# A change to a kernel

A Trainium2 kernel in raw Bass. Each change is traced through the code before it is run; then its result is given, and at the end why.

## The inputs

From the reference program:

~~~python
kernel_name = 'mk_gps_d2_gnn_r8_ede1a0'
~~~

The reference program's inputs, by name, type and shape:

~~~text
x: float32 [384, 1024]
src: int32 [12288]
dst: int32 [12288]
edge_type_5: int32 [12288]
L0_gnn_edge_type_weights: float32 [4]
L0_gnn_wq: float32 [1024, 1024]
L0_gnn_bq: float32 [1024]
L0_gnn_wk: float32 [1024, 1024]
L0_gnn_bk: float32 [1024]
L0_gnn_wv: float32 [1024, 1024]
L0_gnn_bv: float32 [1024]
L0_gnn_wiq: float32 [1024, 1024]
L0_gnn_biq: float32 [1024]
L0_gnn_wik: float32 [1024, 1024]
L0_gnn_bik: float32 [1024]
L0_gnn_wiv: float32 [1024, 1024]
L0_gnn_biv: float32 [1024]
L0_gnn_wo: float32 [1024, 1024]
L0_gnn_bo: float32 [1024]
L0_mix_beta: float32 [16]
L0_mix_Wq: float32 [1024, 1024]
L0_mix_bq: float32 [1024]
L0_mix_Wk: float32 [1024, 1024]
L0_mix_bk: float32 [1024]
L0_mix_Wv: float32 [1024, 1024]
L0_mix_bv: float32 [1024]
L0_mix_Wo: float32 [1024, 1024]
L0_mix_bo: float32 [1024]
L0_ffn_wqkv: float32 [24, 1024]
L0_ffn_w1: float32 [8, 704, 1024]
L0_ffn_w2: float32 [8, 1024, 352]
L1_gnn_W: float32 [1024, 1024]
L1_gnn_a: float32 [1, 2048]
L1_mix_W_Q: float32 [1024, 1024]
L1_mix_W_K: float32 [1024, 1024]
L1_mix_W_V: float32 [1024, 1024]
L1_mix_W_fc: float32 [1024, 1024]
L1_mix_gamma: float32 [1024]
L1_mix_beta: float32 [1024]
L1_ffn_centroids: float32 [8, 1024]
L1_ffn_w1: float32 [8, 1024, 512]
L1_ffn_b1: float32 [8, 512]
L1_ffn_w2: float32 [8, 512, 1024]
L1_ffn_b2: float32 [8, 1024]
L1_ffn_gamma: float32 [8, 1024]
L1_ffn_beta: float32 [8, 1024]
~~~

## The kernel

This version passes the check below. Parts that the changes do not touch are left out, as marked.

~~~python
from contextlib import ExitStack
import numpy as np
import concourse.bass as bass
from concourse import mybir
F32 = mybir.dt.float32
F16 = mybir.dt.float16
BF16 = mybir.dt.bfloat16
I32 = mybir.dt.int32
U32 = mybir.dt.uint32
ALU = mybir.AluOpType
ACT = mybir.ActivationFunctionType
AX = mybir.AxisListType
P = 128
N = 384
NB = N // P
D = 1024
# ... lines 17 to 25 left out
F0 = 352
NE = 8
# ... lines 28 to 34 left out
CH_O = CH_B + 24
# ... lines 36 to 40 left out
LAST = F0 - 2 * P
# ... lines 42 to 46 left out
PAIRS = NE // 2
# ... lines 48 to 61 left out
T_LN3 = T_LN2 + 2 * NB
T_Q = T_LN3 + 2 * NB
T_FE = T_Q + 8
# ... lines 65 to 73 left out
class RouteSems:
    def __init__(self, sem, tag):
# ... lines 76 to 78 left out
        self.slots = sem(tag + "slots")
# ... lines 80 to 85 left out
class PassSems:
    def __init__(self, sem, tag, kind, over):
# ... lines 88 to 97 left out
        self.y_done = sem(tag + "y_done")
# ... lines 99 to 113 left out
def program(nc, x, stream, c32, c16, cols_d, edges_d, erows_d, up0_d, dn0_d, wqkv_d, cent_d,
            bo_g, bo_m, a_lr, gam_d, bet_d, b2_d,
            xs, ys, yo, keys_d, w_lo, w_hi, n_lo, n_hi, out):
    with ExitStack() as ctx:
# ... lines 118 to 122 left out
        xr = sb("xr", [P, NB, D])
        xn = sb("xn", [P, NB, D])
        xnT = sb("xnT", [P, KB, N])
        Y = sb("Y", [P, 6, KB * N])
        G = sb("G", [P, 9216])
# ... lines 128 to 155 left out
        mv = sb("mv", [P, NB, 2])
# ... lines 157 to 160 left out
        rstd = sb("rstd", [P, NB])
# ... lines 162 to 168 left out
        bank = [ctx.enter_context(nc.psum_tensor(f"bank{i}", [P, 512], F32)) for i in range(8)]
# ... lines 170 to 179 left out
        iota = k16[:, 0:384]
        id16 = k16[:, 384:512]
        id384 = k16[:, 512:640]
        token = k16[:, 640:643]
# ... lines 184 to 190 stand in the diff
            return Y[:, s, :].rearrange("p (k n) -> p k n", k=KB)
        def YN(s):
            return Y[:, s, :].rearrange("p (b d) -> p b d", b=NB)
# ... lines 194 to 201 left out
        dn_last = sem("dn_last")
        xs_stored = sem("xs_stored")
        back_in = [sem(f"back_in{b}") for b in range(NB)]
        R0, R1 = RouteSems(sem, "r0_"), RouteSems(sem, "r1_")
        M0, M1s = PassSems(sem, "m0_", 0, False), PassSems(sem, "m1_", 1, False)
        O0, O1 = PassSems(sem, "o0_", 0, True), PassSems(sem, "o1_", 1, True)
        odd_gathered = sem("odd_gathered")
# ... lines 209 to 221 left out
        xn_ready = sem("xn_ready")
        tp_ready = sem("tp_ready")
        t_evicted = sem("t_evicted")
# ... lines 225 to 254 left out
        x1_done = sem("x1_done")
# ... lines 256 to 262 left out
        gates_ready = sem("gates_ready")
# ... lines 264 to 275 left out
        S = G[:, 0:4 * NB * N].rearrange("p (u b n) -> p u b n", u=4, b=NB)
        PT = G[:, 4608:4608 + 4 * NB * N].rearrange("p (u b n) -> p u b n", u=4, b=NB)
        XgT = [Y[:, a, o:o + 1024].rearrange("p (k n) -> p k n", k=KB) for a, o in ((0, 0), (2, 1024))]
        Xg = Y[:, 0, 1024:2048]
# ... lines 280 to 291 left out
        dnb_over = G[0:LAST, 8192:9216]
# ... lines 293 to 325 left out
        Xgs = [Xg, g8[8]]
# ... lines 327 to 329 left out
        def _(sp):
            for b in range(NB):
                sp.dma_start(xr[:, b, :], x[b * P:(b + 1) * P, :]).then_inc(x_in[b], 16)
# ... lines 333 to 364 left out
            def load_dn(e):
                sp.dma_start(ringf[:, 6144:8192].rearrange("p (k n) -> p k n", k=2),
                             dn0_d[e, 0:2 * P, :].rearrange("(k p) n -> p k n", p=P)).then_inc(dn_in, 16)
                sp.dma_start(dnb, dn0_d[e, 2 * P:F0, :]).then_inc(dn_in, 16)
            for j in range(4):
                sp.wait_ge(chunk_used, CH_L1 - 8 + ((j + 1) * UPW - 1) // 1024 + 1)
                load_up(0, j)
# ... lines 372 to 386 stand in the diff
                load_dn(e - 1)
            sp.wait_ge(M0.up_used, 4 * NE)
            for r in range(6):
                load(r, CH_L1 + r)
            sp.wait_ge(M0.dn_used, NE - 1)
# ... lines 392 to 428 left out
                load_w1(1, r)
            for r in (0, 4):
                load_w2(1, r)
# ... lines 432 to 441 stand in the diff
                for j in range(4):
                    sp.wait_ge(M1s.up_used, 4 * i - 7 + j)
                    for r in (j, 4 + j):
                        load_w1(i, r)
            for i in range(1, PAIRS):
                if i < PAIRS - 1:
                    for j in range(4):
                        sp.wait_ge(M1s.dn_used, 4 * i - 3 + j)
# ... lines 450 to 453 left out
            for half in range(2):
                for b in range(NB):
                    sp.wait_ge(y_ready, 3 * half + b + 1)
                    o = slice(half * 512, (half + 1) * 512)
                    sp.dma_start(out[b * P:(b + 1) * P, o], xr[:, b, o]).then_inc(stored, 16)
            sp.wait_ge(stored, 32 * NB)
        @block.gpsimd
        def _(pool):
            step = Chain(pool, gstep)
            def put(table, at, what, e, done, n, **how):
                if n:
                    pool.wait_ge(done, 16 * n)
                pool.indirect_dma_start(table, bass.IndirectOffsetOnAxis(ap=at[:, e:e + 1], axis=0),
                                        what[:, e:e + 1], None, **how).then_inc(done, 16)
# ... lines 468 to 495 left out
            def table_in(dst, table, done):
                pool.wait_ge(done, 16 * (ET // 2))
# ... lines 498 to 506 left out
            pool.wait_ge(xn_ready, NB)
            for b in range(NB):
                pool.tensor_tensor(xr[:, b, :], xr[:, b, :], rows[:, 0, :], ALU.add).then_inc(bias_added, 1)
# ... lines 510 to 512 left out
            def gather(dst, src, col, done):
                pool.indirect_dma_start(dst, None, src, bass.IndirectOffsetOnAxis(ap=idx[:, col:col + 1], axis=0))\
                    .then_inc(done, 16)
            def experts(R, S, turns):
                for e in range(1, turns):
                    pool.wait_ge(R.rows_known, 1 if e < 4 else 2)
                    if e == 1:
                        pool.wait_ge(xs_stored, 48)
# ... lines 521 to 523 left out
            def pairs():
                pool.wait_ge(R1.rows_known, 1)
                pool.wait_ge(xs_stored, 96)
                for i in range(1, PAIRS):
                    if i > 2:
                        pool.wait_ge(M1s.xt_ready, 2 * i - 2)
# ... lines 530 to 539 left out
            def overflow(R, S, kind, choices, rounds, last):
                for v in range(rounds * NE):
# ... lines 542 to 544 left out
                    if kind == 0:
                        for j in range(4):
                            pool.dma_start(G[:, j * UPW:(j + 1) * UPW], up0_d[e, j]).then_inc(S.weights, 16)
# ... lines 548 to 550 left out
                        pool.dma_start(dnb_over, dn0_d[e, 2 * P:F0, :]).then_inc(S.weights, 16)
                    else:
                        for r in range(SLOTS):
                            c = CH_F1 + 16 * (e // 2) + 8 * (r // 4) + 4 * (e % 2) + r % 4
                            pool.dma_start(G[:, r * 1024:(r + 1) * 1024], stream[c]).then_inc(S.weights, 16)
# ... lines 556 to 569 left out
            pool.wait_ge(xn_ready, 3 * NB)
            pool.dma_start(Y[:, 5, 0:2048], a_lr.to_broadcast([P, 2 * D])).then_inc(l1_rows_in, 16)
            pairs()
            pool.wait_ge(xn_ready, 4 * NB)
            for b in range(NB):
                pool.tensor_tensor(xr[:, b, :], xr[:, b, :], xn[:, b, :], ALU.add).then_inc(feats_added, 1)
            over1 = branch(R1, 1)
            pool.wait_ge(M1s.up_used, 4 * (PAIRS - 1))
# ... lines 578 to 581 left out
        def _(act):
# ... lines 583 to 589 left out
            def store_block(src, b):
                act.dma_start(xs[b * P:(b + 1) * P, :], src[:, b, :]).then_inc(xs_stored, 16)
# ... lines 592 to 594 left out
            def evict_half(first, b, i):
                act.wait_ge(tp_ready, first + 2 * b + i + 1)
                act.activation(xnT[:, 4 * i:4 * i + 4, b * P:(b + 1) * P],
                               bank[i][:].rearrange("p (k n) -> p k n", k=4), ACT.Copy).then_inc(t_evicted, 1)
# ... lines 599 to 602 left out
            for b in range(NB):
                for i in range(2):
                    n = 2 * b + i
                    act.wait_ge(tp_ready, n + 1)
                    act.activation(xnT[:, 4 * i:4 * i + 4, b * P:(b + 1) * P],
                                   bank[n % 4][:].rearrange("p (k n) -> p k n", k=4), ACT.Copy).then_inc(t_evicted, 1)
# ... lines 609 to 617 left out
            def evict_T(layer, m):
# ... lines 619 to 627 left out
                act.activation(dst, bank[m % 2][:, 0:N], ACT.Identity, bias=bi, scale=sc).then_inc(t_evicted, 1)
# ... lines 629 to 649 left out
            with act.Fori(0, 2) as j:
                for m in range(KB):
                    act.wait_ge(chunk_used, CH_B + 8 * j + m + 1)
                    act.activation(Y[:, bass.ds(j, 1), m * N:(m + 1) * N].rearrange("p a n -> p (a n)"),
                                   bank[m % 2][:, 0:N], ACT.Identity,
                                   bias=sbias[:, bass.ds(j * 8 + 48 + m, 1)],
                                   scale=scale[:, bass.ds(j * 8 + 48 + m, 1)]).then_inc(t_evicted, 1)
            def evict_N(base, dst, func, done):
                for half in range(2):
                    act.wait_ge(chunk_used, base + 4 * half + 4)
                    for b in range(NB):
                        act.activation(dst[:, b, half * 512:(half + 1) * 512],
                                       bank[2 + 3 * half + b][:], func).then_inc(done, 1)
# ... lines 663 to 669 left out
            def turn_out(p, a):
                for mb in range(NB):
# ... lines 672 to 674 left out
                    act.activation(PT[:, 2 * (p % 2) + a, mb, :], bank[4 + mb][:, 0:N], ACT.Copy).then_inc(pt_taken, 1)
            def evict_v2(half):
                act.wait_ge(chunk_used, CH_B + 16 + 4 * half + 4)
                for b in range(NB):
                    act.activation(YN(3)[:, b, half * 512:(half + 1) * 512],
                                   bank[2 + 3 * half + b][:], ACT.Copy).then_inc(v2_done, 1)
# ... lines 681 to 691 left out
            def store_normed(b):
                act.wait_ge(xn_ready, NB + b + 1)
# ... lines 694 to 707 left out
            def rows_T(S, v, kind, e, buf=0, came=0):
                for i in range(2):
                    act.wait_ge(S.xt_ready, 2 * v + i + 1)
                    if kind == 0:
                        last = act.activation(XgT[buf][:, 4 * i:4 * i + 4, :].rearrange("p k n -> p (k n)"),
                                              bank[came + i][:], ACT.Copy)
# ... lines 714 to 720 left out
            def act_hidden(S, v, kind, e):
                if kind == 0:
                    act.wait_ge(S.up_used, 4 * v + 4)
                    act.activation(sg, bank[2][:, 0:F0], ACT.Sigmoid).then_inc(S.sig_done, 1)
# ... lines 725 to 730 left out
            def output(S, v, kind, rows_out, free):
                if kind == 0:
                    act.wait_ge(S.dn_used, v + 1)
                    if free:
                        act.wait_ge(S.y_stored, 16 * v)
                    for half in range(2):
                        last = act.activation(Yb[:, half * 512:(half + 1) * 512], bank[5 + half][:], ACT.Copy)
                    last.then_inc(S.y_done, 1)
                act.wait_ge(S.y_done, v + 1)
                act.dma_start(rows_out[bass.ds(v * CAP, CAP), :], Yb).then_inc(S.y_stored, 16)
            def act_experts(S):
                def turn(e, q, free=True, last=False):
# ... lines 743 to 745 left out
                    output(S, e - 1, 0, ys, free)
# ... lines 747 to 755 left out
                    for q in range(2):
                        turn(2 * i + q, q)
                turn(NE - 2, 0)
# ... lines 759 to 765 stand in the diff
                    for a in range(2):
                        g = 8 * (2 * i + a) + k
                        last = act.activation(XgT[i % 2][:, k, a * HC:(a + 1) * HC],
# ... lines 769 to 775 stand in the diff
                act.wait_ge(M1s.ht_ready, i + 1)
                for f in range(FB1):
                    for a in range(2):
# ... lines 779 to 782 left out
                last.then_inc(M1s.ht_done, 1)
            def next_b2(i):
                act.wait_ge(M1s.y_done, i)
# ... lines 786 to 788 left out
            def act_pairs():
# ... lines 790 to 793 left out
                for i in range(PAIRS):
                    pair_hidden(i)
                    if 0 < i <= PAIRS - DIRECT:
                        output(M1s, i - 1, 1, ys, False)
                    if i:
                        next_b2(i)
                    if i + 2 < PAIRS:
# ... lines 801 to 811 left out
            act_experts(M0)
            act_overflow(R0, O0, 0, 0, ROUNDS)
# ... lines 814 to 817 left out
            for b in range(NB):
                for half in range(2):
# ... lines 820 to 823 left out
                    act.activation(YN(0)[:, b, half * 512:(half + 1) * 512],
                                   bank[2 + 3 * half + b][:], ACT.Copy).then_inc(hkv_done, 1)
# ... lines 826 to 830 left out
            for half in range(2):
                act.wait_ge(chunk_used, CH_L1 + 16 + 4 * half + 4)
                for b in range(NB):
                    act.activation(V1[:, b, 8 * half:8 * half + 8, 0:DH],
                                   bank[2 + 3 * half + b][:].rearrange("p (h c) -> p h c", h=8),
                                   ACT.Copy).then_inc(hkv_done, 1)
            act.wait_ge(act_input, EL)
            act.activation(Y[:, 5, :], Y[:, 5, :], ACT.Exp).then_inc(act_output, 1)
            for m in range(KB):
                act.wait_ge(chunk_used, CH_L1 + 24 + m + 1)
                act.activation(YT(1)[:, m, :], bank[m % 2][:, 0:N], ACT.Sigmoid).then_inc(t_evicted, 1)
# ... lines 842 to 858 left out
            store_features(2)
            act_pairs()
            act_overflow(R1, O1, 1, 1, ROUNDS1)
# ... lines 862 to 869 stand in the diff
                                            xn[:, b, (4 * i + k) * P:(4 * i + k + 1) * P], ident)
                    last.then_inc(tp_ready, 1)
            def keep_busy(n, to):
                for _ in range(n):
                    pe.matmul(bank[to][:, 0:N], id16, iota, start=True, stop=True)
            def logits(base, W, n, b):
                pe.wait_ge(t_evicted, base + 2 * b + 2)
                for k in range(KB):
                    last = pe.matmul(bank[2][:, b * n:(b + 1) * n], xtok(k, b), W[:, k, :],
# ... lines 879 to 881 left out
            def block_rows(b, slots, lhs, arrived, start, stop, half=1):
                for r in slots:
                    if b == 0:
                        pe.wait_ge(landed[r], arrived)
                    for k in range(2):
                        last = pe.matmul(bank[2 + 3 * half + b][:], lhs(2 * (r % 4) + k, b), ring[:, r, k * 512:(k + 1) * 512],
                                         start=(start and r == slots[0] and k == 0),
                                         stop=(stop and r == slots[-1] and k == 1), skip_group_check=True)
                    if b == NB - 1:
                        last.then_inc(chunk_used, 1)
                if b < NB - 1 and stop:
                    last.then_inc(block_done, 1)
            def chunk_T(r, rhs, free, arrived, to):
                pe.wait_ge(landed[r], arrived)
                pe.wait_ge(t_evicted, free)
                for k in range(KB):
                    last = pe.matmul(bank[to][:, 0:N], ring[:, r, k * P:(k + 1) * P], rhs(k),
                                     start=(k == 0), stop=(k == KB - 1))
                last.then_inc(chunk_used, 1)
            def chunk_N(r, lhs, k0, half, arrived, start, stop, before=None):
                pe.wait_ge(landed[r], arrived)
# ... lines 903 to 910 left out
            def layer_N(g, lhs, arrived, wait_half):
                for half in range(2):
                    wait_half(half)
                    for kk in range(4):
                        r = 4 * half + kk
                        chunk_N(r, lhs, 2 * kk, half, arrived(r), kk == 0, kk == 3)
# ... lines 917 to 919 left out
            def xtok(k, b):
# ... lines 921 to 931 left out
            for b in range(NB):
                pe.wait_ge(xn_ready, b + 1)
                for i in range(2):
                    n = 2 * b + i
                    if n >= 4:
                        pe.wait_ge(t_evicted, n - 3)
# ... lines 938 to 941 left out
            pe.wait_ge(t_evicted, T_A)
# ... lines 943 to 998 left out
            pe.wait_ge(t_evicted, T_O)
# ... lines 1000 to 1023 left out
            def turn_raw(half, b):
                pe.wait_ge(x1_done, half * NB + b + 1)
                pe.wait_ge(t_evicted, T_LN2 + 2 * b + half - 1)
# ... lines 1027 to 1030 left out
            def raw_logits(b, half):
                pe.wait_ge(t_evicted, T_LN2 + 2 * b + half + 1)
                to = bank[2][:, b * 24:(b + 1) * 24] if b < NB - 1 else bank[5][:, 0:24]
# ... lines 1034 to 1054 left out
            arrived = 16 * (CH_O // 8 + 2)
# ... lines 1056 to 1058 left out
            for b in range(1, NB):
# ... lines 1060 to 1067 left out
                if b < NB - 1:
                    block_rows(b, range(4, 8), tok(4), arrived, False, True)
            block_rows(NB - 1, range(4, 7), tok(4), arrived, False, False)
            rank_rows(R0, 0, NB - 1)
            block_rows(NB - 1, range(7, 8), tok(4), arrived, False, True)
# ... lines 1073 to 1077 left out
            pe.wait_ge(R0.slots, 1)
            pe.wait_ge(xn_ready, 2 * NB - 1)
            for half in range(2):
                select_rows(6 + half, xn, first_rows, half, 0, NB - 1)
            def list_rows(first, last):
                for e in range(first, last):
                    pe.wait_ge(R0.slots, e + 2)
                    for b in range(NB):
                        ins = pe.matmul(bank[1 if e < 4 else 4][:, e:e + 1], slot[:, b, e, :], token[:, b:b + 1],
                                        start=(b == 0), stop=(b == NB - 1))
                ins.then_inc(R0.listed, 1)
            def turn_rows(S, v, first=False):
                pe.wait_ge(S.gathered, 16 * v + 16 if first else 16 * v)
                if not first:
                    pe.wait_ge(S.xt_done, 2 * v)
                for i in range(2):
                    for k in range(4):
                        last = pe.transpose(bank[i][:, k * P:(k + 1) * P], Xg[:, (4 * i + k) * P:(4 * i + k + 1) * P],
                                            ident)
                    last.then_inc(S.xt_ready, 1)
            def up(S, v, kind, W, arrived, buf=0):
                for j in range(4):
                    if j % 2 == 0:
                        pe.wait_ge(S.xt_done, 2 * v + j // 2 + 1)
                    arrived(j)
                    for k in range(2):
                        x_ = XgT[buf][:, 2 * j + k, :]
                        se = dict(start=(j == 0 and k == 0), stop=(j == 3 and k == 1))
                        if kind == 0:
                            for h in range(2):
                                o = j * UPW + (2 * k + h) * F0
                                last = pe.matmul(bank[2 + h][:, 0:F0], x_, W[:, o:o + F0], **se)
                        else:
                            o = j * 1024 + k * 512
                            last = pe.matmul(bank[2][:], x_, W[:, o:o + 512], **se)
                    last.then_inc(S.up_used, 1)
            def turn_hidden(S, v, kind):
                pe.wait_ge(S.h_ready, v + 1)
                for f in range(3 if kind == 0 else 4):
# ... lines 1117 to 1123 stand in the diff
                arrived(0)
                if kind == 0:
                    for half in range(2):
                        for f in range(3):
# ... lines 1128 to 1134 stand in the diff
            keep_busy(3, 3)
            pe.wait_ge(R0.slots, 2)
            pe.wait_ge(xn_ready, 2 * NB)
            for half in range(2):
                select_rows(6 + half, xn, first_rows, half, NB - 1, NB).then_inc(M0.xt_ready, 1)
            def up_arrived0(e):
# ... lines 1141 to 1149 stand in the diff
            def pe_experts(S, R, up_, down_):
                kind = 0
                def turn(e, q):
                    turn_rows(S, e + 1)
                    up_(e, q)
                    down_(e - 1)
# ... lines 1156 to 1161 left out
                pe.wait_ge(gates_ready, 1)
# ... lines 1163 to 1165 left out
                down_(0)
                turn_hidden(S, 1, kind)
                with pe.Fori(1, NE // 2 - 1) as i:
                    for q in range(2):
                        turn(2 * i + q, q)
                turn(NE - 2, 0)
# ... lines 1172 to 1185 stand in the diff
            def pe_overflow(R, S, kind, layer, rounds):
                pe.wait_ge(R.flagged, 1)
                over = pe.value_load(flag[0:1, layer:layer + 1])
                with pe.If(over > 0):
# ... lines 1190 to 1198 left out
                    with pe.Fori(0, rounds) as r:
                        with pe.Fori(0, NE) as e:
# ... lines 1201 to 1203 left out
                            up(S, v, kind, G, lambda j: None)
                            turn_hidden(S, v, kind)
                            if kind == 0:
                                down(S, v, kind, G, dnb_over, lambda j: None, False)
                            else:
                                down1(S, v, G)
            def down1(S, v, W):
                pe.wait_ge(S.ht_done, v + 1)
                for kk in range(2):
                    for half in range(2):
                        r = 4 + 2 * kk + half
                        for k in range(2):
                            last = pe.matmul(bank[5 + half][:], hT[:, 2 * kk + k, :],
                                             W[:, r * 1024 + k * 512:r * 1024 + (k + 1) * 512],
# ... lines 1218 to 1220 left out
            for b in range(NB):
                for half in range(2):
                    o = slice(half * 512, (half + 1) * 512)
                    if b == 0:
                        pe.wait_ge(M0.y_done, NE + half)
                    pe.matmul(last_sums[3 * half + b][:], late_T[:, b * P:(b + 1) * P], Xg[:, o], start=(b > 0),
                              stop=True, skip_group_check=True).then_inc(spread_done, 1)
# ... lines 1228 to 1238 stand in the diff
            pe.wait_ge(pe_input, DIAG)
            for b in range(NB):
                last = pe.matmul(bank[0][:, b * P:(b + 1) * P], ones, dg[:, b, :], start=True, stop=True)
            last.then_inc(pe_output, 1)
            layer_N(0, xtok, arr(2), lambda half: pe.wait_ge(hkv_done, N_K + 3 * half + 3))
# ... lines 1244 to 1257 left out
            for g in range(2):
                if g == 0:
                    pe.wait_ge(product_taken, 1)
                for a in range(4 * g, 4 * g + 4):
                    c = slice(a % 4 * (DH + 1), (a % 4 + 1) * (DH + 1))
# ... lines 1263 to 1268 left out
            def attend(a):
                pe.wait_ge(t_evicted, T_Q + a + 1)
# ... lines 1271 to 1274 left out
                lower, upper = slice(0, DH), slice(DH, P)
                for to, what, own, other in ((4 + 2 * (a % 2), kv, lower, lower), (4 + 2 * (a % 2), kv, upper, upper),
                                             (5 + 2 * (a % 2), ks, lower, upper), (5 + 2 * (a % 2), ks, upper, lower)):
                    last = pe.matmul(bank[to][other, 0:N], what[own, a, :], YT(1)[own, a, :], start=True, stop=True,
                                     skip_group_check=True)
                last.then_inc(product_ready, 1)
            for m in range(KB):
                if m < 2:
                    pe.wait_ge(product_taken, PR_KV + m + 1)
                chunk_T(m, lambda k: xnT[:, k, :], T_Q + m - 1, arr(3)(m), m % 2)
# ... lines 1285 to 1287 left out
            def fc_rows(b, slots):
                for r in slots:
                    if b == 0:
                        pe.wait_ge(landed[r], arr(4)(r))
# ... lines 1292 to 1305 left out
            def turn_features(half, b):
                pe.wait_ge(x2_done, 2 * NB + 2 * b + half + 1)
                pe.wait_ge(t_evicted, T_FE + 2 * b + half - 1)
# ... lines 1309 to 1312 left out
            def affinities(b, half):
                pe.wait_ge(t_evicted, T_FE + 2 * b + half + 1)
                to = bank[2][:, b * NE:(b + 1) * NE] if b < NB - 1 else bank[5][:, 0:NE]
# ... lines 1316 to 1333 left out
            block_rows(2, range(5, 7), tok(2), 0, False, False)
            rank_rows(R1, 0, NB - 1)
            block_rows(2, range(7, 8), tok(2), 0, False, True)
            pe.wait_ge(R1.slots, 1)
# ... lines 1338 to 1348 left out
            pe.wait_ge(R1.slots, 2)
            pe.wait_ge(xh_ready, NB)
            for half in range(2):
                select_rows(pair_banks(0)[half], YN(3), first_pair, half, NB - 1, NB).then_inc(M1s.xt_ready, 1)
            def list_pairs():
                pe.wait_ge(R1.slots, 3)
                for i in range(1, PAIRS):
                    for b in range(NB):
                        last = pe.matmul(bank[4][:, i:i + 1], pair_slots(b, i), token[:, b:b + 1],
                                         start=(b == 0), stop=(b == NB - 1))
                last.then_inc(R1.listed, 1)
            def turn_slots():
                for n in range(DIRECT):
                    for b in range(NB):
                        last = pe.matmul(bank[5 + n][:, b * P:(b + 1) * P], pair_slots(b, PAIRS - DIRECT + n), id16,
                                         start=True, stop=True)
                    last.then_inc(turned_ready, 1)
            def turn_pair_rows(i):
                if i % 2:
                    pe.wait_ge(odd_gathered, 16 * (i // 2) + 16)
                else:
                    pe.wait_ge(M1s.gathered, 16 * (i // 2))
                if i >= 2:
                    pe.wait_ge(M1s.xt_done, i - 1)
                    pe.wait_ge(upper_done, i - 1)
                for h in range(2):
                    for k in range(4):
                        last = pe.transpose(bank[pair_banks(i)[h]][:, k * P:(k + 1) * P],
                                            Xgs[i % 2][:, (4 * h + k) * P:(4 * h + k + 1) * P], ident)
                    last.then_inc(M1s.xt_ready, 1)
            def up_pair(i):
# ... lines 1380 to 1394 stand in the diff
                    elif j == 0:
                        pe.wait_ge(dn_in, 32 * (NE - 1) + 16 * SLOTS)
                    for k in range(2):
# ... lines 1398 to 1402 left out
                    last.then_inc(M1s.up_used, 1)
            def down_pair(i):
                pe.wait_ge(M1s.ht_done, i + 1)
                if i:
                    pe.wait_ge(M1s.y_done, i)
                else:
                    pe.wait_ge(upper_done, 3)
                for kk in range(2):
                    for half in range(2):
                        j = 2 * kk + half
                        pe.wait_ge(quarter_in[j], 16 * NE + 32 * i + 32)
                        for k in range(2):
                            for a in range(2):
                                last = pe.matmul(bank[5 + half][a * HC:(a + 1) * HC, :],
                                                 hT[:, 2 * kk + k, a * HC:(a + 1) * HC],
                                                 w2_of[i][4 * a + j][:, k * 512:(k + 1) * 512],
# ... lines 1419 to 1432 stand in the diff
                last = pe.matmul(sums[3 * half + b][:], spread_T[n][:, b * P:(b + 1) * P], Yp[:, o:o + 512],
                                 start=(n == 0), stop=(n == DIRECT - 1), skip_group_check=True)
                if n == DIRECT - 1:
                    last.then_inc(spread_done, 1)
            pe.wait_ge(M1s.y_done, PAIRS - 1)
            for m in range(6):
                if m == 5:
                    pe.wait_ge(M1s.ht_done, PAIRS)
                spread(0, m // 3, m % 3, Yb)
            down_pair(PAIRS - 1)
            for half in range(2):
                pe.wait_ge(M1s.y_done, PAIRS + half)
                for b in range(NB):
                    spread(1, half, b, Xg)
            pe_overflow(R1, O1, 1, 1, ROUNDS1)
        @block.vector
        def _(v):
# ... lines 1450 to 1453 left out
            def aggregate(b):
                step(v.bn_aggr(mv[:, b, :], st[:, b, :]))
            def rstd_of(n, b=0, z=NB):
                ts(ve[:, b:z], mv[:, b:z, 1], EPS, None, ALU.add).then_inc(var_ready, 1)
                rstd_from(n, b, z)
            def rstd_from(n, b, z):
# ... lines 1460 to 1468 left out
                step(tt(rstd[:, b:z], rs0[:, b:z], nwt[:, b:z], ALU.mult))
# ... lines 1470 to 1477 left out
            def normalise_block(dst, src, b, done):
                ts(dst[:, b, :], src[:, b, :], mv[:, b, 0:1], rstd[:, b:b + 1],
                   ALU.subtract, ALU.mult).then_inc(done, 1)
# ... lines 1481 to 1483 left out
            rstds(0, xr, lambda b: v.wait_ge(x_in[b], 16 if b else 32))
# ... lines 1485 to 1538 left out
            with v.Fori(0, 2) as s:
                step.enter(s, 7)
                v.wait_ge(t_evicted, 8 * s + T_A + 8)
# ... lines 1542 to 1651 left out
            rank, posm, posr, rowid = small(600, 24), small(624, 24), small(648, 24), small(672, 24)
# ... lines 1653 to 1658 left out
            def assign_two(a, z):
                ts(A16[:, a:z], places3[:, a:z], 1.5, None, ALU.is_lt).then_inc(R0.assigned, 1)
# ... lines 1661 to 1668 left out
            def route_logits(a, z, arrived):
                v.wait_ge(pe_output, arrived)
# ... lines 1671 to 1714 left out
            for b in range(NB):
                d = xr[:, b, 0:512]
                tt(d, d, bank[2 + b][:], ALU.add).then_inc(x1_done, 1)
            for b in range(NB):
                v.wait_ge(x1_done, b + 1)
                half_stats(xr, b, 0)
            for b in range(NB):
# ... lines 1722 to 1725 left out
                d = xr[:, b, 512:1024]
                tt(d, d, bank[5 + b][:], ALU.add).then_inc(x1_done, 1)
                v.wait_ge(x1_done, NB + b + 1)
                step(half_stats(xr, b, 1))
                aggregate(b)
                rstd_of(1 + b, b, b + 1)
                if b < NB - 1:
                    normalise_block(xn, xr, b, xn_ready)
# ... lines 1734 to 1736 left out
                step(ts(shift[:, b, :], gate_sums, mv[:, b, 0:1], rstd[:, b:b + 1], ALU.mult, ALU.mult))
                if b == 1:
# ... lines 1739 to 1741 left out
                    ranked_part(R0, 0, 2)
                    first_slots(0, 2).then_inc(R0.slots, 1)
            def one_hot_slots(e, where):
                for b in range(NB):
                    last = ts(slot[:, b, e, :], iota[:, 1:CAP + 1], where[:, b * 8 + e:b * 8 + e + 1], None, ALU.is_equal)
                return last
            def route(R, cap):
                ranked_part(R, NB - 1, NB)
# ... lines 1750 to 1759 stand in the diff
                v.tensor_copy(flag[:, 0:1], cmax).then_inc(R.flagged, 1)
            def rows_back(oh, rows_, c, score, out_):
                step(tt(b3(ohk), oh, b3(inr), ALU.mult))
# ... lines 1763 to 1766 left out
            def half_slots(a, z):
                return tt(hslot[:, :, a:z, :],
                          iota[:, 1:HC + 1].unsqueeze(1).unsqueeze(1).to_broadcast([P, NB, z - a, HC]),
                          b3(posm)[:, :, a:z].unsqueeze(3).to_broadcast([P, NB, z - a, HC]), ALU.is_equal)
            def scores(R, ohs, ss, cap, base):
                step(tt(rowid, rank, base, ALU.add))
                step(ts(inr, rank, float(cap), None, ALU.is_lt))
                direct = NE - 1 if R is R0 else 2 * (PAIRS - DIRECT)
                step(v.memset(b3(inr)[:, :, direct:NE], 0.0))
                if R is R0:
# ... lines 1777 to 1781 left out
            def v_hidden(S, v_, kind, chain):
                if kind == 0:
                    v.wait_ge(S.sig_done, v_ + 1)
                    chain(tt(hid[:, 0:F0], sg, bank[2][:, 0:F0], ALU.mult))
                    tt(hid[:, 0:F0], hid[:, 0:F0], bank[3][:, 0:F0], ALU.mult).then_inc(S.h_ready, 1)
                    v.wait_ge(S.ht_ready, v_ + 1)
                    v.tensor_copy(hT[:, 0:2, :].rearrange("p f n -> p (f n)"), bank[4][:, 0:2 * P])
                    v.tensor_copy(hT[0:LAST, 2, :], bank[4][0:LAST, 2 * P:3 * P]).then_inc(S.ht_done, 1)
                else:
                    v.wait_ge(S.up_used, 4 * v_ + 4)
                    v.tensor_copy(hid, bank[2][:]).then_inc(S.h_ready, 1)
            def v_output(S, v_, arrived, free):
                v.wait_ge(S.dn_used, 4 * v_ + 4)
                arrived(v_)
                if free:
                    v.wait_ge(S.y_stored, 16 * v_)
                for half in range(2):
                    o = slice(half * 512, (half + 1) * 512)
                    last = tt(Yb[:, o], bank[5 + half][:], b2row[:, o], ALU.add)
                last.then_inc(S.y_done, 1)
            def v_experts():
                v.wait_ge(turned_ready, 1)
                v.tensor_copy(late_T, bank[7][:])
                with v.Fori(1, NE) as e:
                    step.enter(e - 1, 1)
                    v_hidden(M0, e, 0, step)
                    step.leave(NE - 1)
            def v_rows_T(i):
                v.wait_ge(M1s.xt_ready, 2 * i + 2)
                for k in range(4):
                    for a in range(2):
                        g = 8 * (2 * i + a) + 4 + k
                        last = ts(XgT[i % 2][:, 4 + k, a * HC:(a + 1) * HC],
                                  bank[pair_banks(i)[1]][:, k * P + a * HC:k * P + (a + 1) * HC],
                                  cols[:, C_GAM + g:C_GAM + g + 1], cols[:, C_BET + g:C_BET + g + 1], ALU.mult, ALU.add)
                last.then_inc(upper_done, 1)
            def v_pairs():
# ... lines 1819 to 1831 left out
                for half in range(2):
                    v.wait_ge(M1s.dn_used, 4 * PAIRS - 1 + half)
                    o = slice(half * 512, (half + 1) * 512)
                    tt(Xg[:, o], bank[5 + half][:], b2row[:, o], ALU.add).then_inc(M1s.y_done, 1)
# ... lines 1836 to 1839 left out
            def v_overflow(R, S, kind, layer, choices, cap, rounds, over_col):
# ... lines 1841 to 1843 left out
                with v.If(over > 0):
# ... lines 1845 to 1882 left out
                    for m in range(n):
# ... lines 1884 to 1886 left out
                        stt(xr[:, b, :], Xg, sco[:, m:m + 1], xr[:, b, :], ALU.mult, ALU.add).then_inc(S.turn, 1)
# ... lines 1888 to 1890 left out
            normalise_block(xn, xr, NB - 1, xn_ready)
            route_choice(NB - 1, NB, GM)
            assign_two(NB - 1, NB)
            route(R0, CAP)
            picks(0, NB)
            tt(dlt, m2, m1, ALU.subtract).then_inc(act_input, 1)
# ... lines 1897 to 1900 left out
            scores(R0, [oh1, oh2], [m1, m2], CAP, ebase)
            v_hidden(M0, 0, 0, step)
            for e in (NE - 1, NE - 2):
# ... lines 1904 to 1906 left out
                for b in range(NB if e == NE - 1 else 1):
                    m = b if e == NE - 1 else NB
                    last = ts(gated[:, m * P:(m + 1) * P], iota[:, 1:CAP + 1], posm[:, b * 8 + e:b * 8 + e + 1],
                              g7[:, b:b + 1], ALU.is_equal, ALU.mult)
                step(last)
            v.memset(tick[:, 0:1], 0.0).then_inc(gates_ready, 1)
            v_experts()
            v_overflow(R0, O0, 0, 0, 2, CAP, ROUNDS, 32)
            for b in range(NB):
                v.wait_ge(back_in[b], 32)
                for c in range(2):
                    ins = stt(xr[:, b, :], back[:, c * NB + b, :], sc[:, c * NB + b:c * NB + b + 1], xr[:, b, :],
                              ALU.mult, ALU.add)
                    step(ins)
                for half in range(2):
                    v.wait_ge(spread_done, 2 * b + half + 1)
                    d = xr[:, b, half * 512:(half + 1) * 512]
                    tt(d, d, last_sums[3 * half + b][:], ALU.add).then_inc(x2_done, 1)
                    v.wait_ge(x2_done, 2 * b + half + 1)
                    last = half_stats(xr, b, half)
# ... lines 1927 to 1933 stand in the diff
                v.wait_ge(hkv_done, 2 * b + 2)
                step(v.tensor_tensor_reduce(out=prod, in0=h[:, b, :], in1=a_l, scale=1.0, scalar=0.0,
                                            op0=ALU.mult, op1=ALU.add, accum_out=al[:, b:b + 1]))
# ... lines 1937 to 1948 left out
            for b in range(NB):
                last = tt(xr[:, b, :], xr[:, b, :], rows[:, 1, :], ALU.add)
# ... lines 1951 to 1970 left out
            xf = xr[:].rearrange("p b d -> p (b d)")
# ... lines 1972 to 1975 left out
            for a in range(8):
# ... lines 1977 to 1980 left out
                for own, other in ((slice(0, DH), slice(DH, P)), (slice(DH, P), slice(0, DH))):
# ... lines 1982 to 1996 left out
            def unit_features(b):
                ts(xh[:, b, :], xr[:, b, :], mv[:, b, 0:1], root2[:, b, 1:2], ALU.subtract, ALU.mult).then_inc(xh_ready, 1)
            def normalise_features(b):
                ts(xn[:, b, :], xr[:, b, :], mv[:, b, 0:1], root2[:, b, 0:1], ALU.subtract, ALU.mult).then_inc(xn_ready, 1)
# ... lines 2001 to 2013 left out
            def route_pairs():
                ranked_part(R1, NB - 1, NB)
                first_pair_slots(NB - 1, NB).then_inc(R1.slots, 1)
                v.tensor_copy(rank, bank[2][:, 96:120])
                step(v.tensor_reduce(cmax, bank[2][:, 120:128], AX.X, ALU.max))
                half_slots(2, NE).then_inc(R1.slots, 1)
# ... lines 2020 to 2022 left out
                v.tensor_copy(idx[:, 1:PAIRS], bank[4][:, 1:PAIRS]).then_inc(R1.rows_known, 1)
                v.memset(tick[:, 0:1], 0.0).then_inc(R1.flagged, 1)
            def mixed_features(b, half):
# ... lines 2026 to 2029 left out
                o = slice(half * 512, (half + 1) * 512)
                tt(z3[:, b, o], bank[2 + 3 * half + b][:], xn[:, b, o], ALU.add).then_inc(zf_done, 1)
                v.wait_ge(zf_done, 2 * b + half + 1)
                step(half_stats(z3, b, half))
            def features(b):
                aggregate(b)
                ts(ve[:, b:b + 1], mv[:, b:b + 1, 1], EPS, None, ALU.add).then_inc(var_ready, 1)
                step(stt(z3[:, b, :], z3[:, b, :], mv[:, b, 0:1], rows[:, 0, :], ALU.subtract, ALU.mult))
                rstd_from(7 + 2 * b, b, b + 1)
                for half in range(2):
                    o = slice(half * 512, (half + 1) * 512)
                    stt(xr[:, b, o], z3[:, b, o], rstd[:, b:b + 1], xr[:, b, o], ALU.mult, ALU.add).then_inc(x2_done, 1)
                for half in range(2):
                    v.wait_ge(x2_done, 2 * NB + 2 * b + half + 1)
                    last = half_stats(xr, b, half)
                step(last)
                aggregate(b)
                ts(var2[:, b, 0:1], mv[:, b, 1:2], EPS, None, ALU.add)
                ts(var2[:, b, 1:2], mv[:, b, 1:2], 1.0 + EPS, EPS * EPS, ALU.mult, ALU.add).then_inc(var_ready, 1)
# ... lines 2049 to 2060 left out
            first_pair_slots(0, NB - 1).then_inc(R1.slots, 1)
            mixed_features(NB - 1, 1)
            features(NB - 1)
            roots_of(NB - 1, NB)
# ... lines 2065 to 2080 stand in the diff
            v_pairs()
            v_overflow(R1, O1, 1, 1, 1, HC, ROUNDS1, 40)
            for half in range(2):
                for b in range(NB):
                    v.wait_ge(spread_done, 6 + 3 * half + b + 1)
                    d = xr[:, b, half * 512:(half + 1) * 512]
# ... lines 2087 to 2130 left out
    I = {k: np.asarray(a) for k, a in inputs.items()}
# ... lines 2132 to 2157 left out
        args.append(nc.dram_tensor(name, (n, D), F32, kind="Internal").ap())
# ... lines 2159 to 2165 left out
~~~

## The check

Each version is built for the chip and then run in the instruction-level simulator with its race detector on. The run must end, and the outputs must be finite and agree with the reference within bounds. A version can fail by a data race, a semaphore race, a deadlock, NaN or inf, wrong values, a read of memory that it has not written, or a refusal by the build. The simulator fills memory that was never written with NaN and refuses most reads of bytes that still belong to an earlier tile. The race detector takes semaphore waits and drains, with what follows from them, as order. Queue order serves between TensorE's matmuls and transposes, except in the row-tile case below; on another engine it does not order a compute instruction's write after an earlier compute instruction's read, whatever the distance. It also counts as data races, when nothing orders them, two engines on one PSUM bank and 32-partition quadrant, reads included; two matmuls from different row tiles of one tiling mode into one bank and quadrant; and two Pool instructions in which different Q7 cores both read or both write the same 16 partitions, the cores being counted from each operand's start partition. A wait on an engine's compute instruction covers its earlier compute instructions. Most reads of SBUF or PSUM bytes last written under another tensor's name are refused, padding included.

## Change 1, to the kernel above

~~~diff
--- before.py
+++ after.py
@@ -184,7 +184,7 @@
         later16 = k16[:, 644:772]
         ones16 = k16[:, 772:900]
         sums = [bank[i] for i in (0, 1, 2, 3, 7, 4)]
-        last_sums = [bank[i] for i in (2, 3, 4, 1, 6, 7)]
+        last_sums = [bank[i] for i in range(2, 8)]
         def pair_banks(i):
             return ((3, 6), (0, 1), (3, 7), (0, 1))[i]
         def YT(s):
@@ -372,15 +372,15 @@
             sp.wait_ge(chunk_used, CH_L1)
             sp.wait_ge(xs_stored, 16 * NB)
             load_dn(0)
-            sp.wait_ge(x1_done, 6)
-            sp.dma_start(G[:, 6144:8192].rearrange("p (k n) -> p k n", k=2),
-                         dn0_d[NE - 1, 0:2 * P, :].rearrange("(k p) n -> p k n", p=P)).then_inc(dn_last, 16)
-            sp.dma_start(dnb_over, dn0_d[NE - 1, 2 * P:F0, :]).then_inc(dn_last, 16)
             def next_up(e):
                 for j in range(4):
                     sp.wait_ge(M0.up_used, 4 * e - 3 + j)
                     load_up(e, j)
             next_up(1)
+            sp.wait_ge(x1_done, 6)
+            sp.dma_start(G[:, 6144:8192].rearrange("p (k n) -> p k n", k=2),
+                         dn0_d[NE - 1, 0:2 * P, :].rearrange("(k p) n -> p k n", p=P)).then_inc(dn_last, 16)
+            sp.dma_start(dnb_over, dn0_d[NE - 1, 2 * P:F0, :]).then_inc(dn_last, 16)
             with sp.Fori(2, NE) as e:
                 next_up(e)
                 sp.wait_ge(M0.dn_used, e - 1)
@@ -432,10 +432,10 @@
             sp.wait_ge(x2_done, 4 * NB - 1)
             load_w2(0, 7)
             sp.wait_ge(pe_output, AFF2)
+            sp.wait_ge(xs_stored, 32 * NB)
             for r in (1, 5, 2):
                 load_w2(1, r)
             sp.wait_ge(M1s.xt_ready, 2)
-            sp.wait_ge(odd_gathered, 16)
             for r in (6, 3, 7):
                 load_w2(1, r)
             for i in range(2, PAIRS):
@@ -759,7 +759,7 @@
                 turn(NE - 1, 1, last=True)
                 for half in range(2):
                     act.wait_ge(S.dn_used, NE + half)
-                    act.activation(Xg[:, half * 512:(half + 1) * 512], bank[5 + half][:], ACT.Copy).then_inc(S.y_done, 1)
+                    act.activation(Xg[:, half * 512:(half + 1) * 512], bank[half][:], ACT.Copy).then_inc(S.y_done, 1)
             def pair_rows_T(i):
                 act.wait_ge(M1s.xt_ready, 2 * i + 1)
                 for k in range(4):
@@ -769,7 +769,7 @@
                                               bank[pair_banks(i)[0]][:, k * P + a * HC:k * P + (a + 1) * HC], ACT.Identity,
                                               scale=cols[:, C_GAM + g:C_GAM + g + 1],
                                               bias=cols[:, C_BET + g:C_BET + g + 1])
-                    if i == 0 and k == 1:
+                    if i < 2 and k == 1:
                         last.then_inc(t_evicted, 1)
                 last.then_inc(M1s.xt_done, 1)
             def pair_hidden(i):
@@ -862,8 +862,9 @@
         @block.tensor
         def _(pe):
             def turn_block(base, normed_before, b):
-                pe.wait_ge(xn_ready, normed_before + b + 1)
                 for i in range(2):
+                    if i or b or base != T_LN3:
+                        pe.wait_ge(xn_ready, normed_before + b + 1)
                     pe.wait_ge(t_evicted, base + 2 * b + i - 1)
                     for k in range(4):
                         last = pe.transpose(bank[i][:, k * P:(k + 1) * P],
@@ -1117,7 +1118,7 @@
                     n = LAST if kind == 0 and f == 2 else P
                     last = pe.transpose(bank[4][0:n, f * P:(f + 1) * P], hid[:, f * P:f * P + n], ident)
                 last.then_inc(S.ht_ready, 1)
-            def down(S, v, kind, W, Wb, arrived, free, by_half=False):
+            def down(S, v, kind, W, Wb, arrived, free, by_half=False, to=5):
                 pe.wait_ge(S.ht_done, v + 1)
                 if free:
                     pe.wait_ge(S.y_done, v)
@@ -1128,7 +1129,7 @@
                             h_ = hT[0:LAST, f, :] if f == 2 else hT[:, f, :]
                             w_ = (Wb[:, half * 512:(half + 1) * 512] if f == 2 else
                                   W[:, 6144 + f * 1024 + half * 512:6144 + f * 1024 + (half + 1) * 512])
-                            last = pe.matmul(bank[5 + half][:], h_, w_, start=(f == 0), stop=(f == 2))
+                            last = pe.matmul(bank[to + half][:], h_, w_, start=(f == 0), stop=(f == 2))
                         if half or by_half:
                             last.then_inc(S.dn_used, 1)
             rank_rows(R0, NB - 1, NB)
@@ -1141,9 +1142,9 @@
                 return lambda j: pe.wait_ge(quarter_in[j], 16 * e + 16)
             def first_up_arrived(j):
                 if j == 0:
-                    pe.wait_ge(R0.slots, 3)
-                elif j < 3:
-                    list_rows(*((1, 4), (4, NE))[j - 1])
+                    list_rows(1, 4)
+                if j == 2:
+                    list_rows(4, NE)
                 pe.wait_ge(quarter_in[j], 16)
             def dn_arrived0(e):
                 return lambda j: pe.wait_ge(dn_in, 32 * e + 32)
@@ -1172,14 +1173,14 @@
                 up_(NE - 1, 1)
                 down_(NE - 2)
                 turn_hidden(S, NE - 1, kind)
+                down_(NE - 1)
                 pe.wait_ge(M0.y_done, NE - 1)
                 for half in range(2):
                     pe.matmul(last_sums[3 * half][:], late_T[:, 3 * P:4 * P], Yb[:, half * 512:(half + 1) * 512],
                               start=True, stop=False, skip_group_check=True)
-                down_(NE - 1)
             def down0(e):
                 if isinstance(e, int) and e == NE - 1:
-                    down(M0, e, 0, G, dnb_over, lambda j: pe.wait_ge(dn_last, 32), True, True)
+                    down(M0, e, 0, G, dnb_over, lambda j: pe.wait_ge(dn_last, 32), False, True, 0)
                 else:
                     down(M0, e, 0, ringf, dnb, dn_arrived0(e), not isinstance(e, int) or e > 0)
             pe_experts(M0, R0, lambda e, b: up(M0, e, 0, ringf, up_arrived0(e), b), down0)
@@ -1228,11 +1229,16 @@
             pe_overflow(R0, O0, 0, 0, ROUNDS)
             def arr(g):
                 return lambda r: 16 * (CH_L1 // 8 + g + 1)
+            pe.wait_ge(gates_ready, 2)
             turn_block(T_LN3, 2 * NB, 0)
             for b in range(NB):
+                if b == 0:
+                    pe.wait_ge(t_evicted, T_LN3 + 1)
+                    block_rows(0, range(0, 2), xtok, arr(0)(0), True, False, 0)
                 pe.wait_ge(t_evicted, T_LN3 + 2 * b + 2)
                 for half in range(2):
-                    block_rows(b, range(4 * half, 4 * half + 4), xtok, arr(0)(half), True, True, half)
+                    first = 2 if b == 0 and half == 0 else 4 * half
+                    block_rows(b, range(first, 4 * half + 4), xtok, arr(0)(half), first % 4 == 0, True, half)
                     if b == 0:
                         turn_block(T_LN3, 2 * NB, half + 1)
             layer_N(0, xtok, arr(1), lambda half: pe.wait_ge(hkv_done, 2 * NB - 1 + half))
@@ -1380,15 +1386,12 @@
                 if i:
                     pe.wait_ge(M1s.h_ready, i)
                 for j in range(4):
-                    if i == 0 and j == 0:
-                        pe.wait_ge(t_evicted, T_FE + 2 * NB + 1)
-                        list_pairs()
-                    elif j == (i == 0):
+                    if i < 2 and j == 0:
+                        pe.wait_ge(t_evicted, T_FE + 2 * NB + 1 + i)
+                    elif j == (i < 2):
                         pe.wait_ge(M1s.xt_done, i + 1)
                     if j == 2:
                         pe.wait_ge(upper_done, i + 1)
-                    if i == 0 and j == 3:
-                        turn_pair_rows(1)
                     if i:
                         for r in (j, 4 + j):
                             pe.wait_ge(landed[r], 16 * (CH_F1 // 8 + i))
@@ -1419,14 +1422,18 @@
                                                  start=(kk == 0 and k == 0), stop=(kk == 1 and k == 1),
                                                  skip_group_check=True)
                         last.then_inc(M1s.dn_used, 1)
+            list_pairs()
             for i in range(PAIRS):
                 up_pair(i)
-                if i:
+                if i == 0:
+                    turn_pair_rows(1)
+                    turn_slots()
+                else:
+                    if i == 1:
+                        turn_pair_rows(2)
                     down_pair(i - 1)
-                if i + 2 < PAIRS:
-                    turn_pair_rows(i + 2)
-                if i == 0:
-                    turn_slots()
+                    if i == 1:
+                        turn_pair_rows(3)
                 turn_hidden(M1s, i, 1)
             def spread(n, half, b, Yp):
                 o = half * 512
@@ -1750,10 +1757,12 @@
                 first_slots(NB - 1, NB).then_inc(R.slots, 1)
                 v.tensor_copy(rank, bank[2][:, 96:120])
                 v.tensor_reduce(cmax, bank[2][:, 120:128], AX.X, ALU.max)
-                for e in range(1, NE):
+                for e in range(1, 4):
                     one_hot_slots(e, posm).then_inc(R.slots, 1)
                 v.wait_ge(R.listed, 1)
                 v.tensor_copy(idx[:, 1:4], bank[1][:, 1:4]).then_inc(R.rows_known, 1)
+                for e in range(4, NE):
+                    one_hot_slots(e, posm).then_inc(R.slots, 1)
                 v.wait_ge(R.listed, 2)
                 v.tensor_copy(idx[:, 4:NE], bank[4][:, 4:NE]).then_inc(R.rows_known, 1)
                 step(ts(cmax, cmax, float(cap), None, ALU.is_gt))
@@ -1927,7 +1936,12 @@
                 step(last)
                 aggregate(b)
                 rstd_of(4 + b, b, b + 1)
-                normalise_block(xn, xr, b, xn_ready)
+                if b == 0:
+                    for half, done in ((0, gates_ready), (1, xn_ready)):
+                        o = slice(half * 512, (half + 1) * 512)
+                        ts(xn[:, b, o], xr[:, b, o], mv[:, b, 0:1], rstd[:, b:b + 1], ALU.subtract, ALU.mult).then_inc(done, 1)
+                else:
+                    normalise_block(xn, xr, b, xn_ready)
             v.wait_ge(l1_rows_in, 48)
             h = YN(0)
             for b in range(NB):
@@ -2065,16 +2079,16 @@
             first_choice(NB - 1, NB)
             unit_features(NB - 1)
             route_pairs()
-            for b in range(NB):
-                normalise_features(b)
+            v_rows_T(0)
             step(tt(gat, small(120, 24), aff, ALU.mult))
             step(v.tensor_reduce(small(204, 3), gat3, AX.X, ALU.add))
             tt(small(24, 3), small(204, 3), root, ALU.mult).then_inc(act_input, 1)
-            v_rows_T(0)
             v.wait_ge(act_output, AF)
             scores(R1, [oh1], [m1], HC, hbase)
+            for b in range(NB):
+                normalise_features(b)
+            v_hidden(M1s, 0, 1, step)
             v_rows_T(1)
-            v_hidden(M1s, 0, 1, step)
             for n in range(DIRECT):
                 v.wait_ge(turned_ready, n + 2)
                 v.tensor_copy(spread_T[n], bank[5 + n][:, 0:N])
~~~

### Trace

**Step 1, the hunks in order.**
- `last_sums` becomes banks 2..7 instead of 2,3,4,1,6,7; only entry 3 moves, from bank 1 to bank 5.
- SP: the `dn_last` loads of G and `dnb_over`, with the `x1_done` 6 wait, move behind `next_up(1)`.
- SP: `xs_stored` 96 is awaited before `load_w2(1, ...)`; the wait on `odd_gathered` 16 goes.
- ACT: the last expert output is read from banks 0/1 instead of 5/6.
- ACT: `pair_rows_T` increments `t_evicted` for i = 1 as well.
- PE: `turn_block` skips one `xn_ready` wait; `down` gains `to`.
- PE: `list_rows` runs at j = 0 and j = 2; `down_(NE - 1)` goes ahead of the late matmuls, without `free`, into banks 0/1.
- PE: layer 1 starts block 0 on half a transpose, behind `gates_ready` 2.
- PE pairs: `list_pairs`, `turn_pair_rows` and `turn_slots` are reordered.
- DVE: `route` makes slots 4..7 after `rows_known` 1; block 0 is normalised in halves; the layer 1 tail is reordered.

**Step 2, last expert banks.** Can `down_(7)` overwrite unread data in banks 0/1? Their last contents are the `turn_rows` transposes for e = 7. `up` waits `S.xt_done, 2 * v + j // 2 + 1`, up to 16, so ACT has read both. The down then waits `ht_done` 8. `dn_used` is 7 after e = 0..6, then 8 and 9 through `by_half`; ACT waits `NE + half` = 8, 9 and reads bank 0, then 1. The dropped `free` wait protected banks 5/6, which this call no longer writes.

**Step 3, the sums.** After `y_done` 7, PE writes bank 2 and bank 5 with `start=True`. Bank 5 held e = 6, read before `y_done` 7. Bank 2 held the hidden product of e = 7; `h_ready` 8 follows the DVE reads, and DVE itself waited `sig_done`. The later blocks write 3, 4, 6, 7: bank 3 is covered by `h_ready`, bank 4 by `ht_done`, bank 6 by `y_done` 7, and bank 7 by the early `late_T` copy, which precedes the DVE expert loop. For b = 0, `start=(b > 0)` is False and accumulates on the opened sums. `y_done` reaches 8 and 9 for the waits `NE + half`, so Xg is read only after each half is written. Whether the overflow branch preserves these banks is in left-out lines; banks 2, 3, 4 and 6 were sums before too.

**Step 4, the `dn_last` move.** Could SP stall? `next_up(1)` needs `up_used` 1..4 from `up(0)`, whose weights were loaded earlier and which does not read `dn_last`. Only `down_(7)` is seen waiting `dn_last` 32. The `x1_done` 6 wait still stands before the load, so no cycle appears.

**Step 5, `route` and `list_rows`.** Slot counts: 1 and 2 from `first_slots`, then e = 1..3 give 3, 4, 5. PE at j = 0 has `xt_done` 1, then waits `e + 2` = 3, 4, 5 and lists into bank 1. That gives `listed` 1, DVE copies idx 1..3, then gives 6..9. PE at j = 2 waits 6..9 and lists into bank 4. Neither side waits for the other's later half. Does `up` overwrite bank 2 while DVE reads ranks? The rank copy and the `cmax` reduce precede slot 3, and the list precedes the first matmul. `turn_hidden(0)` writes bank 4 only after `h_ready` 1, which follows the idx 4..7 copy on DVE.

**Step 6, half-normalised block 0.** `gates_ready` was 1 from the memset; the first half makes it 2, the second raises `xn_ready` to 7, the same total as before. Transposes i = 0 read columns 0:512, exactly the first half; i = 1 waits `xn_ready` 7. Banks 0/1 were last read by ACT for Xg: `spread_done` 1 lies behind `y_done` 8 and PE itself waited 9.

The early rows use r = 0, 1, so k = 0..3, which eviction `T_LN3 + 1` wrote. They open bank 2 with start at r = 0 and stop False, so `block_done` is not raised. The second call starts at r = 2 with `first % 4 == 0` False and stop True: one increment. The half 1 call starts at 4 with start True. Bank 2 and bank 5 of block 0 were read by DVE before `gates_ready` 2. Blocks 1 and 2 write 3, 6, 4, 7 after `turn_block` has waited `xn_ready` 8 and 9, later than DVE's reads of those sums.

**Step 7, SP and `odd_gathered`.** The old wait implied `xs_stored` 96, since Pool's `pairs` waits that before gathering. The new code waits it directly, earlier. The total 96 is all six stores, so partial DMA counts cannot meet it. ACT issues `store_features(2)` before `act_pairs`, so nothing there needs these w2 loads. The destinations of `load_w2` are left out; the reader of YN(3) on PE is covered by `xt_ready` 2. The gather's own destination `g8[8]` is separate by name.

**Step 8, `t_evicted` in pairs.** i = 0 gives T_FE+7, i = 1 gives T_FE+8; PE waits `T_FE + 2 * NB + 1 + i`. At j = 0 it reads k = 0, 1, which the k == 1 increment covers. `elif j == (i < 2)` waits `xt_done` at j = 1 for i < 2 and at j = 0 for i ≥ 2; `upper_done` still guards j = 2.

**Step 9, PE and DVE pair order.** `list_pairs` waits slots 3, after DVE has read bank 2, and writes bank 4, last read in `mixed_features` before that. Then `up_pair(0)` needs `upper_done` 1, and `v_rows_T(0)` is now directly behind `route_pairs`. `turn_pair_rows(1)` follows with `odd_gathered` 16, which needs only `rows_known` and the stores. `turn_slots` writes banks 5 and 6; bank 6 held pair 0's upper half, freed by `upper_done` 1 already waited in `up_pair(0)`.

`turn_hidden(0)` needs `h_ready` 1, and `v_hidden` now precedes `v_rows_T(1)`. `up_pair(1)` needs `upper_done` 2, from transposes already issued. `turn_pair_rows(2)` is next, then `down_pair(0)` waits `upper_done` 3, which those transposes feed. Would a hidden `v_hidden(1)` before `v_rows_T(2)` block? It needs `up_used` 8 from `up_pair(1)`, already issued; either order ends. `upper_done` 3 follows the DVE copies of banks 5/6, so the down cannot overwrite them unread. XgT[0] is rewritten for pair 2 only after transposes queued behind `up_pair(0)`.

**Step 10, moved `normalise_features`.** Pool waits `xn_ready` 12 only after `pairs()`, whose i = 3 gather needs `xt_ready` 4 from `turn_pair_rows(1)`; no loop back to DVE. It reads xr, `mv`, `root2`; Pool's write to xr follows `xn_ready` 12. `scores` now runs first; printed lines write `rowid`, `inr` and scratch. Where `root2` lies is left out. The `act_output` AF wait depends on ACT, which at most awaits `xt_ready` 3, reachable since `v_rows_T(0)` is done.

**Step 11, weighing.** No fault was found. The riskiest access is the early layer 1 write of bank 2 from half-transposed rows, closed by `pe.wait_ge(gates_ready, 2)` together with `pe.wait_ge(t_evicted, T_LN3 + 1)`. Residual doubt lies in the left-out w2 destinations and the hidden ACT and DVE pair loops. The forecast is a pass.

Verdict before the run: it passes the check (chance of passing: 82 in 100).

### Result

The version passed the check. It also gave the right result on a Trainium2 chip.

## Why change 1 passed

A near version failed with a data race:

~~~text
PsumBankConflict: PSUM bank conflict (core 0): Activation READ(bank1) and the earlier PE WRITE(bank1) both use PSUM bank 1, partitions 0-31, and nothing orders them: the earlier instruction is PE instruction #1329 and engine Activation is only synchronized with PE instructions through #1327.
Prior Instruction I-4734 :  PE Matmult out=[dt.float32@bank1_set:[[512, 128], [1, 512]]] in=[dt.float32@Y_set+2560:[[18432, 128], [1, 512]], dt.float32@Y_set+5888:[[18432, 128], [1, 128]]] start_tensor_calc=True stop_tensor_calc=False tile_size=(128, 128) tile_position=(0, 0) 
[cut]
~~~

From that version to this one:

~~~diff
--- before.py
+++ after.py
@@ -185,5 +185,5 @@
         ones16 = k16[:, 772:900]
         sums = [bank[i] for i in (0, 1, 2, 3, 7, 4)]
-        last_sums = [bank[i] for i in (2, 3, 4, 1, 6, 7)]
+        last_sums = [bank[i] for i in range(2, 8)]
         def pair_banks(i):
             return ((3, 6), (0, 1), (3, 7), (0, 1))[i]
~~~

The easiest place to break is the end of the first expert pass. `down_(NE - 1)` now writes banks 0 and 1, and ACT reads them with `bank[half][:]` after `dn_used` 8 and 9. PE then waits only `pe.wait_ge(M0.y_done, NE - 1)`, that is 7. This covers the output of expert 6 and says nothing of ACT's last two reads. PE next opens `last_sums[0]` and `last_sums[3]` with `start=True, stop=False`.

`last_sums = [bank[i] for i in range(2, 8)]` makes these banks 2 and 5, so they are disjoint from ACT's banks 0 and 1. Bank 5 is free because it held expert 6, read before `y_done` 7.

The near version differs only in that line: its entry 3 is bank 1. The message shows a PE write to bank 1 with start True and stop False, instruction #1329, against an ACT read of bank 1 ordered only through #1327. That fits the half 1 late matmul, with #1327 likely the last down matmul. The rule comes from the check and the message; the PSUM page states the same, that two engines on one bank and quadrant need ordering.

The trace in hindsight. The forecast was right. Steps 2 and 3 decided it: `dn_used` 8 and 9 order ACT's reads after the down matmuls, and "Bank 5 held e = 6, read before `y_done` 7" closes the moved sum. What the trace did not spell out is that ACT's reads of banks 0 and 1 stay open past `y_done` 7, so that the old entry, bank 1, would race. Step 11 named the early layer 1 write as riskiest; the near run points to the late sums instead. Steps 3, 7, 9 and 10 leaned on left-out lines (overflow, w2 destinations, the pair loops, `root2`). The pass settles those doubts only for the paths that this run took in the simulator, and the chip run gave the right result.

To carry over. When a matmul result is moved to other PSUM banks and a later matmul is queued right behind it, list every bank that later matmul opens and check that its wait covers the reader of the new banks, or that the banks are disjoint.
